# Moving the first edge windows to the GpSimd queue and reordering the prologue on SP, ScalarE and VectorE

A Trainium2 kernel in raw Bass, reviewed for correctness before it was run.

## The reference

~~~python
import numpy as np
import jax
import jax.numpy as jnp
def _softmax(x, axis=-1):
    return jax.nn.softmax(x, axis=axis)
def _gelu(x):
    return jax.nn.gelu(x, approximate=True)
def _silu(x):
    return jax.nn.silu(x)
def _sigmoid(x):
    return jax.nn.sigmoid(x)
def _layernorm(x, axis=-1, eps=1e-05):
    m = jnp.mean(x, axis=axis, keepdims=True)
    v = jnp.var(x, axis=axis, keepdims=True)
    return (x - m) / jnp.sqrt(v + eps)
def _scatter_add(tgt, idx, src, axis=0):
    return tgt.at[idx].add(src)
def _segment_sum(src, seg, n):
    return jax.ops.segment_sum(src, seg, n)
kernel_name = 'mk_gps_d1_gnn_r8_13bfae'
def setup_inputs(seed: int=0):
    np.random.seed(seed)
    _w = jnp.asarray
    def _rec_inputs():
        import jax
        import jax.numpy as jnp
        _gk = jax.random.key(seed)
        x = -8.776e-05 + 1 * jax.random.normal(jax.random.fold_in(_gk, 1), (1250, 512), jnp.float32)
        _s = jax.random.randint(jax.random.fold_in(_gk, 2), (20000,), 0, 1250, jnp.int32)
        _d = jax.random.randint(jax.random.fold_in(_gk, 3), (20000,), 0, 1250, jnp.int32)
        _loop = jnp.arange(1250, dtype=jnp.int32)
        src = jnp.concatenate([_s, _d, _loop])
        dst = jnp.concatenate([_d, _s, _loop])
        _o = jnp.argsort(dst, stable=True)
        src = src[_o]
        dst = dst[_o]
        edge_attr_8 = jax.random.uniform(jax.random.fold_in(_gk, 11), (41250, 8), jnp.float32, 0.0, 0.999999)
        return (x, src, dst, edge_attr_8)
    x, src, dst, edge_attr_8 = _rec_inputs()
    def _L0_gnn_setup():
        import jax, jax.numpy as jnp
        import numpy as np
        N, E, D, H = (1250, 20000, 512, 8)
        HD = D // H
        SCALE = HD ** (-0.5)
        def _layernorm(x, g, b):
            mu = jnp.mean(x, axis=-1, keepdims=True)
            var = jnp.mean(jnp.square(x - mu), axis=-1, keepdims=True)
            return (x - mu) * jax.lax.rsqrt(var + 1e-05) * g + b
        key = jax.random.key(seed)
        ks = jax.random.split(key, 12)
        s = D ** (-0.5)
        return {'x': jax.random.normal(ks[0], (N, D), jnp.float32), 'edge_index': jax.random.randint(ks[1], (2, E), 0, N, jnp.int64), 'edge_weights': jax.random.uniform(ks[2], (E, H), jnp.float32), 'ln_g': jnp.ones((D,), jnp.float32), 'ln_b': jnp.zeros((D,), jnp.float32), 'Wq': jax.random.normal(ks[3], (D, D), jnp.float32) * s, 'bq': jnp.zeros((D,), jnp.float32), 'Wk': jax.random.normal(ks[4], (D, D), jnp.float32) * s, 'bk': jnp.zeros((D,), jnp.float32), 'Wv': jax.random.normal(ks[5], (D, D), jnp.float32) * s, 'bv': jnp.zeros((D,), jnp.float32), 'W1': jax.random.normal(ks[6], (D, D), jnp.float32) * s, 'b1': jnp.zeros((D,), jnp.float32), 'W2': jax.random.normal(ks[7], (D, D), jnp.float32) * s, 'b2': jnp.zeros((D,), jnp.float32)}
    _L0_gnn_all = _L0_gnn_setup()
    _L0_gnn_in = {k: v for k, v in _L0_gnn_all.items() if k in ('ln_g', 'ln_b', 'Wq', 'bq', 'Wk', 'bk', 'Wv', 'bv', 'W1', 'b1', 'W2', 'b2')}
    del _L0_gnn_all
    def _L0_mix_setup():
        import jax, jax.numpy as jnp
        import numpy as np
        B, S, DM = (4, 1024, 512)
        H = 8
        D = DM // H
        def _feature_map(t):
            return jax.nn.elu(t) + 1.0
        key = jax.random.key(seed)
        ks = jax.random.split(key, 9)
        s = 1.0 / np.sqrt(DM)
        x = jax.random.normal(ks[0], (B, S, DM), dtype=jnp.float32)
        Wq = jax.random.normal(ks[1], (DM, DM), dtype=jnp.float32) * s
        bq = jnp.zeros((DM,), dtype=jnp.float32)
        Wk = jax.random.normal(ks[2], (DM, DM), dtype=jnp.float32) * s
        bk = jnp.zeros((DM,), dtype=jnp.float32)
        Wv = jax.random.normal(ks[3], (DM, DM), dtype=jnp.float32) * s
        bv = jnp.zeros((DM,), dtype=jnp.float32)
        Wp = jax.random.normal(ks[4], (DM, DM), dtype=jnp.float32) * s
        bp = jnp.zeros((DM,), dtype=jnp.float32)
        return {'x': x, 'Wq': Wq, 'bq': bq, 'Wk': Wk, 'bk': bk, 'Wv': Wv, 'bv': bv, 'Wp': Wp, 'bp': bp}
    _L0_mix_all = _L0_mix_setup()
    _L0_mix_in = {k: v for k, v in _L0_mix_all.items() if k in ('Wq', 'bq', 'Wk', 'bk', 'Wv', 'bv', 'Wp', 'bp')}
    del _L0_mix_all
    def _L0_ffn_setup():
        import jax, jax.numpy as jnp
        import numpy as np
        MARK_AX = 0
        OPCODE_BASE = 16
        OP_SHL = OPCODE_BASE + 23
        OP_SHR = OPCODE_BASE + 24
        ALU_LO = 64
        ALU_HI = 80
        AX_CARRY_LO = 96
        OUTPUT_LO = 128
        OUTPUT_HI = 144
        B, SEQ, D = (8, 4096, 512)
        key = jax.random.key(seed)
        ks = jax.random.split(key, 6)
        x = jax.random.uniform(ks[0], (B, SEQ, D), dtype=jnp.float32) * 0.4
        mark = (jax.random.uniform(ks[1], (B, SEQ)) < 0.75).astype(jnp.float32)
        op_sel = jax.random.randint(ks[2], (B, SEQ), 0, 3)
        lo = jax.random.randint(ks[3], (B, SEQ), 0, 16)
        hi = jax.random.randint(ks[4], (B, SEQ), 0, 16)
        sa = jax.random.randint(ks[5], (B, SEQ), 0, 16)
        oh = lambda idx: jax.nn.one_hot(idx, 16, dtype=jnp.float32)
        x = x.at[..., MARK_AX].set(mark)
        x = x.at[..., OP_SHL].set((op_sel == 1).astype(jnp.float32))
        x = x.at[..., OP_SHR].set((op_sel == 2).astype(jnp.float32))
        x = x.at[..., ALU_LO:ALU_LO + 16].set(oh(lo))
        x = x.at[..., ALU_HI:ALU_HI + 16].set(oh(hi))
        x = x.at[..., AX_CARRY_LO:AX_CARRY_LO + 16].set(oh(sa))
        return {'x_bd': x}
    _L0_ffn_all = _L0_ffn_setup()
    _L0_ffn_in = {k: v for k, v in _L0_ffn_all.items() if k in ()}
    del _L0_ffn_all
    return {'x': x, 'src': src, 'dst': dst, 'edge_attr_8': edge_attr_8, 'L0_gnn_ln_g': _L0_gnn_in['ln_g'], 'L0_gnn_ln_b': _L0_gnn_in['ln_b'], 'L0_gnn_Wq': _L0_gnn_in['Wq'], 'L0_gnn_bq': _L0_gnn_in['bq'], 'L0_gnn_Wk': _L0_gnn_in['Wk'], 'L0_gnn_bk': _L0_gnn_in['bk'], 'L0_gnn_Wv': _L0_gnn_in['Wv'], 'L0_gnn_bv': _L0_gnn_in['bv'], 'L0_gnn_W1': _L0_gnn_in['W1'], 'L0_gnn_b1': _L0_gnn_in['b1'], 'L0_gnn_W2': _L0_gnn_in['W2'], 'L0_gnn_b2': _L0_gnn_in['b2'], 'L0_mix_Wq': _L0_mix_in['Wq'], 'L0_mix_bq': _L0_mix_in['bq'], 'L0_mix_Wk': _L0_mix_in['Wk'], 'L0_mix_bk': _L0_mix_in['bk'], 'L0_mix_Wv': _L0_mix_in['Wv'], 'L0_mix_bv': _L0_mix_in['bv'], 'L0_mix_Wp': _L0_mix_in['Wp'], 'L0_mix_bp': _L0_mix_in['bp']}
def reference(x, src, dst, edge_attr_8, L0_gnn_ln_g, L0_gnn_ln_b, L0_gnn_Wq, L0_gnn_bq, L0_gnn_Wk, L0_gnn_bk, L0_gnn_Wv, L0_gnn_bv, L0_gnn_W1, L0_gnn_b1, L0_gnn_W2, L0_gnn_b2, L0_mix_Wq, L0_mix_bq, L0_mix_Wk, L0_mix_bk, L0_mix_Wv, L0_mix_bv, L0_mix_Wp, L0_mix_bp):
    import jax
    import jax.numpy as jnp
    def _L0_gnn_ref(x, edge_index, edge_weights, ln_g, ln_b, Wq, bq, Wk, bk, Wv, bv, W1, b1, W2, b2):
        import jax, jax.numpy as jnp
        import numpy as np
        N, E, D, H = (1250, 20000, 512, 8)
        HD = D // H
        SCALE = HD ** (-0.5)
        def _layernorm(x, g, b):
            mu = jnp.mean(x, axis=-1, keepdims=True)
            var = jnp.mean(jnp.square(x - mu), axis=-1, keepdims=True)
            return (x - mu) * jax.lax.rsqrt(var + 1e-05) * g + b
        origin, destination = (edge_index[0], edge_index[1])
        x_norm = _layernorm(x, ln_g, ln_b)
        q = (x_norm @ Wq + bq).reshape(N, H, HD)
        k = (x_norm @ Wk + bk).reshape(N, H, HD)
        v = (x_norm @ Wv + bv).reshape(N, H, HD)
        scores = jnp.einsum('ehd,ehd->eh', q[origin], k[destination]) * SCALE
        ws = scores * edge_weights
        seg_max = jax.ops.segment_max(ws, origin, num_segments=N)
        seg_max = jnp.where(jnp.isfinite(seg_max), seg_max, 0.0)
        e = jnp.exp(ws - seg_max[origin])
        denom = jax.ops.segment_sum(e, origin, num_segments=N)
        att = e / (denom[origin] + 1e-16)
        weighted_values = att[:, :, None] * v[destination]
        values = jax.ops.segment_sum(weighted_values, origin, num_segments=N)
        values = values.reshape(N, D)
        values = (values @ W1 + b1) @ W2 + b2
        return x + values
    def _L0_mix_ref(x, Wq, bq, Wk, bk, Wv, bv, Wp, bp):
        import jax, jax.numpy as jnp
        import numpy as np
        B, S, DM = (4, 1024, 512)
        H = 8
        D = DM // H
        def _feature_map(t):
            return jax.nn.elu(t) + 1.0
        b, s, _ = x.shape
        q = _feature_map(x @ Wq + bq).reshape(b, s, H, D)
        k = _feature_map(x @ Wk + bk).reshape(b, s, H, D)
        v = (x @ Wv + bv).reshape(b, s, H, D)
        kv = jnp.einsum('bshd,bshe->bhde', k, v)
        z = 1.0 / jnp.einsum('bshd,bhd->bsh', q, k.sum(axis=1))
        out = jnp.einsum('bshd,bhde,bsh->bshe', q, kv, z)
        out = out.reshape(b, s, H * D)
        return out @ Wp + bp
    def _L0_ffn_ref(x_bd):
        import jax, jax.numpy as jnp
        import numpy as np
        MARK_AX = 0
        OPCODE_BASE = 16
        OP_SHL = OPCODE_BASE + 23
        OP_SHR = OPCODE_BASE + 24
        ALU_LO = 64
        ALU_HI = 80
        AX_CARRY_LO = 96
        OUTPUT_LO = 128
        OUTPUT_HI = 144
        B, SEQ, D = (8, 4096, 512)
        hot = x_bd > 0.5
        first16 = lambda off: jnp.argmax(hot[..., off:off + 16], axis=-1).astype(jnp.int32)
        lo = first16(ALU_LO)
        hi = first16(ALU_HI)
        sa = first16(AX_CARRY_LO)
        val = lo + 16 * hi
        shl = jnp.left_shift(val, sa) & 255
        shr = jnp.right_shift(val, sa)
        mark = hot[..., MARK_AX]
        is_shl = hot[..., OP_SHL]
        is_shr = jnp.logical_and(hot[..., OP_SHR], jnp.logical_not(is_shl))
        act_shl = jnp.logical_and(mark, is_shl)
        act_shr = jnp.logical_and(mark, is_shr)
        active = jnp.logical_or(act_shl, act_shr)
        res = jnp.where(act_shl, shl, jnp.where(act_shr, shr, 0))
        res = jnp.clip(res, 0, 255)
        rlo = res & 15
        rhi = res >> 4
        amp = 2.0 * active.astype(x_bd.dtype)
        add_lo = amp[..., None] * jax.nn.one_hot(rlo, 16, dtype=x_bd.dtype)
        add_hi = amp[..., None] * jax.nn.one_hot(rhi, 16, dtype=x_bd.dtype)
        out = x_bd.at[..., OUTPUT_LO:OUTPUT_LO + 16].add(add_lo)
        out = out.at[..., OUTPUT_HI:OUTPUT_HI + 16].add(add_hi)
        return out
    edge_index = jnp.stack([src, dst])
    xn = _layernorm(x, axis=-1)
    x = x + _L0_gnn_ref(xn, edge_index, edge_attr_8, L0_gnn_ln_g, L0_gnn_ln_b, L0_gnn_Wq, L0_gnn_bq, L0_gnn_Wk, L0_gnn_bk, L0_gnn_Wv, L0_gnn_bv, L0_gnn_W1, L0_gnn_b1, L0_gnn_W2, L0_gnn_b2) + _L0_mix_ref(xn[None], L0_mix_Wq, L0_mix_bq, L0_mix_Wk, L0_mix_bk, L0_mix_Wv, L0_mix_bv, L0_mix_Wp, L0_mix_bp)[0]
    x = x + _L0_ffn_ref(_layernorm(x, axis=-1)[None])[0]
    return x
_drawn_inputs = setup_inputs
def setup_inputs(seed=0):
    import zlib
    import numpy as np
    out = dict(_drawn_inputs(seed))
    spreads = {'L0_gnn_ln_g': (1.0, 0.2),
     'L0_gnn_ln_b': (0.0, 0.1),
     'L0_gnn_bq': (0.0, 0.8),
     'L0_gnn_bk': (0.0, 0.8),
     'L0_gnn_bv': (0.0, 0.1),
     'L0_gnn_b1': (0.0, 0.1),
     'L0_gnn_b2': (0.0, 0.1),
     'L0_mix_bq': (0.0, 2.0),
     'L0_mix_bk': (0.0, 2.0),
     'L0_mix_bv': (0.0, 0.1),
     'L0_mix_bp': (0.0, 0.1)}
    factors = {'L0_mix_Wq': 21.937, 'L0_mix_Wk': 8.0, 'L0_mix_Wv': 3.879}
    for name, (base, spread) in spreads.items():
        noise = np.random.default_rng([zlib.crc32(name.encode()), seed]).standard_normal(out[name].shape)
        drawn = base * np.exp(spread * noise) if base else spread * noise
        out[name] = jnp.asarray(drawn.astype(out[name].dtype))
    for name, factor in factors.items():
        out[name] = (out[name] * factor).astype(out[name].dtype)
    return out
~~~

## The kernel before

This version passed the check below.

Parts that the change does not touch are left out, as marked.

~~~python
import concourse.bass as bass
from concourse import mybir
from contextlib import ExitStack
F32 = mybir.dt.float32
BF16 = mybir.dt.bfloat16
I32 = mybir.dt.int32
U32 = mybir.dt.uint32
ALU = mybir.AluOpType
ACT = mybir.ActivationFunctionType
AX = mybir.AxisListType
N, D, H = 1250, 512, 8
HD = D // H
E = 41250
P = 128
NT = 10
NP = NT * P
LAST = N - (NT - 1) * P
KC = D // P
PIECES = ((0, 4), (4, 4), (8, 2))
HV = HD + 1
SCALE = HD ** -0.5
EPS = 1e-5
RNE = 12582912.0
QL = 125
CJ = 15
NCH = 22
CE = QL * CJ
HALO = 65
WIN = HALO + CJ
RING = 11
THIRDS = ((0, 6), (6, 15), (15, NCH))
X = 110
COLS = N + X
CELLS = NP * COLS
FAR = 4.0e6
EMPTY = 1.2345678
BIG = 2.0 ** 126
FLOOR = -9.0e37
SLOTS = 16
AHEAD = tuple(57 * k + 85 for k in range(NCH))
EDGE = tuple(min(a, N) for a in AHEAD[:-1]) + (COLS,)
PARTS = tuple(-(-(b - a) // 57) for a, b in zip((0,) + EDGE, EDGE))
GROUPS = ((0, 512), (512, 512), (1024, COLS - 1024))
READY = (10, 19, 22)
NW = 3 * NT
NU = NW * 4
GT = E // QL
SW = D + 2 * H
ND = NU // 2
NB = 7
ODD_ON_ACT = ((2,), (1, 2), ())
OVER_MASK = (((3, 1), (1, 1), (2, 0), (2, 1)), ((3, 1), (1, 1), (2, 0), (2, 1)), ((2, 0), (2, 1), (3, 1), (0, 0), (1, 0)))
FIN = ((0, 8), (8, 2))
# ... lines 54 to 64 left out
def lay_order(d):
    late = d // 2 >= 2 * NT
    if d % 2:
        order = ((1, 0), (0, 0), (0, 1), (1, 1))
    else:
        order = ((0, 0), (0, 1), (1, 1)) if late else ((1, 1), (0, 0), (0, 1))
    return [(2 * d + 2 + i, hh) for i, hh in order if d + 1 < ND and laid(2 * d + 2 + i, hh)]
def four(d):
# ... lines 73 to 84 left out
K_BEHIND = {("q", 1, 1): 0, ("k", 1, 0): 1, ("k", 1, 2): 2, ("v", 4): 3, ("v", 6): 4, ("v", 7): 5,
            ("q", 2, 3): 6, ("k", 2, 3): 7, ("v", 9): 8, ("mq", 0, 1): 9}
TAU = [("x", 0, k) for k in range(KC)] + [("x", 1, k) for k in range(KC)] + [("k", 0)]
TAU += [("x", 2, k) for k in range(KC)] + [("k", t) for t in range(1, NT)]
TAU_OF = {what: i for i, what in enumerate(TAU)}
PROJ = [("w1t", m) for m in range(KC)] + [("w12", m) for m in range(KC)] + [("parts",), ("ball",)]
# ... lines 91 to 101 left out
PROJ_OF = {what: i for i, what in enumerate(PROJ)}
USES = []
# ... lines 104 to 119 left out
USE_OF = {what: i for i, what in enumerate(USES)}
LAID = [x for d in range(ND) for x in lay_order(d)]
LAID_OF = {x: i for i, x in enumerate(LAID)}
def gps_layer(nc, x, src, dst, w_edge, ln_g, ln_b, Wq, bq, Wk, bk, Wv, bv, W1, b1, W2, b2,
              mWq, mbq, mWk, mbk, mWv, mbv, mWp, mbp, out):
    ctx = ExitStack()
    with ctx:
        ctx.enter_context(nc.allow_non_contiguous_dma(reason="columns of biases; rows of edges"))
        def sb(name, shape, dt=F32):
            return ctx.enter_context(nc.sbuf_tensor(name, shape, dt))
        def sem(name):
            return ctx.enter_context(nc.semaphore(name))
        def dram(name, shape):
            return nc.dram_tensor(name, shape, F32).ap()
# ... lines 134 to 137 left out
        XRES = sb("XRES", [P, NT, D])
        KT = sb("KT", [P, KC, N])
        QT = sb("QT", [P, KC, NP])
        V = sb("V", [P, NT, D])
        QMN = sb("QMN", [P, KC * NP])
        pay = sb("pay", [P, RING, CJ, H])
        idx = sb("idx", [P, NCH, CJ], U32)
        oc = sb("oc", [QL, NCH, CJ])
        dc = sb("dc", [QL, NCH, CJ])
        AR = sb("AR", [P, 21568])
        ident = sb("ident", [P, P])
# ... lines 149 to 153 left out
        lane = sb("lane", [P, 1])
        limits = sb("limits", [P, NCH])
        bias_row = [sb(f"bias_row{i}", [P, D]) for i in range(3)]
        cols = sb("cols", [P, 8, KC])
# ... lines 158 to 162 left out
        MV = sb("MV", [P, NT, 2])
# ... lines 164 to 177 left out
        MX = [sb(f"MX{g}", [P, NT, H]) for g in range(3)]
        DG = [sb(f"DG{g}", [P, NT, H]) for g in range(3)]
# ... lines 180 to 198 left out
        KM = [ar(13312 + 512 * i, 512) for i in range(2)]
        VM = [ar((14336, 19456)[i], 520).rearrange("p (h c) -> p h c", h=H) for i in range(2)]
# ... lines 201 to 204 left out
        KVW = ar(8192, 2048).rearrange("p (k n) -> p k n", k=KC)
        sWq, sWk, sWv = slot[0], slot[3], slot[2]
        sMq, sMk, sMv = slot[0], slot[3], slot[2]
        sMp = ar(14856, 2048).rearrange("p (k n) -> p k n", k=KC)
# ... lines 209 to 220 left out
        QM = QMN[:, :].rearrange("p (k n) -> p k n", k=KC)
        num = QMN[:, :].rearrange("p (t d) -> p t d", t=NT)
        key = QMN[0:QL, 0:NCH * WIN].rearrange("p (k w) -> p k w", w=WIN)
        r2B = QMN[:, 1760:3040]
        same = QMN[0:QL, 3040:3520].bitcast(BF16).rearrange("p (j h) -> p j h", j=CJ)
        loser = QMN[0:QL, 3520:3850].rearrange("p (k j) -> p k j", k=NCH)
        e1 = QMN[0:QL, 4000:4330]
        e2 = QMN[0:QL, 4330:4660]
        zeq = QMN[0:QL, 4330:4660].rearrange("p (k j) -> p k j", k=NCH)
        cell = QMN[0:QL, 4660:4990].rearrange("p (k j) -> p k j", k=NCH)
        oneslot = QMN[0:QL, 0:SLOTS * X].rearrange("p (s x) -> p s x", s=SLOTS)
        oc1 = QMN[0:QL, 4000:4160].rearrange("p (c s) -> p c s", c=NT)
# ... lines 233 to 236 left out
        adj = QMN[0:QL, 3056:3066]
        sW, dW = ([to[0:QL, m, 4 * P:4 * P + (b - a) * WIN].bitcast(I32).rearrange("p (k w) -> p k w", w=WIN)
                   for m, (a, b) in enumerate(THIRDS)] for to in (QT, KT))
        dtmp = QMN[0:QL, 4000:4330].rearrange("p (k j) -> p k j", k=NCH)
        wchk = V[0:QL, 4:10, :].rearrange("p t d -> p (t d)")[:, 0:330 * H].rearrange("p (t h) -> p t h", h=H)
        wide = [ar(a, 512) for a in (0, 512, 1024, 1536, 20544, 21056, 19520, 20032)]
        payf = pay[:, :, :, :].rearrange("p r j h -> p (r j h)")
        narrow = [ar(384 * i, 384) for i in range(5)] + [payf[:, 512:896], wide[6], payf[:, 896:1280]]
        PT = [[[half[2 * i + hh] for hh in range(2)] for i in range(4)] for half in (wide, wide, narrow)]
# ... lines 246 to 269 left out
        g_pen = ar(15076, QL, QL)
        g_eq = ar(15201, QL, QL)
        g_of, g_last = ar(15326, 1, QL), ar(15327, 1, QL)
        g_sc, g_ws, g_tm, g_mn = (ar(15328 + 8 * i, H, QL) for i in range(4))
        g_df, g_ex = (ar(15360 + 16 * i, 16, QL) for i in range(2))
        g_prod = ar(19520, 512)
        g_new = ar(20032, SW, QL)
        g_o, g_d, g_wi = (ar(20560 + i, 1, QL).bitcast(U32) for i in range(3))
        g_rec = ar(20563, H)
        g_init = ar(20571, SW)
        bank = [ctx.enter_context(nc.psum_tensor(f"bank{i}", [P, 512], F32)) for i in range(8)]
        s_const = sem("consts_ready")
        s_zt = sem("empty_tile_ready")
        s_pad = sem("pads_ready")
        s_edges = [sem(f"edges_loaded{i}") for i in range(3)]
        s_x = [sem(f"x_loaded{j}") for j in range(3)]
        s_xb = sem("x_loaded_first_half")
        s_xpad = sem("x_padded")
        s_col = sem("columns_loaded")
        s_colp = sem("columns_turned")
        s_cols = sem("columns_ready")
        s_row = sem("rows_loaded")
        s_w4 = [sem(f"weights_loaded{i}") for i in range(4)]
        s_mk_l, s_mv_l, s_mp_l, s_w1_l, s_w2_l = (sem(n) for n in (
            "mk_loaded", "mv_loaded", "mp_loaded", "w1_loaded", "w2_loaded"))
        s_empty = [sem(f"emptied{i}") for i in range(4)]
        s_pay = [sem(f"weights_of_edges{i}") for i in range(4)]
        s_idx = sem("cells_ready")
        s_sc = [sem(f"scattered{i}") for i in range(2)]
        s_lists = sem("losers_listed")
        s_wx = sem("loser_weights")
# ... lines 301 to 319 left out
        s_r2b = sem("gain2_row_ready")
        s_xn = sem("normed")
        s_res = sem("residual_ready")
        s_tt = sem("transposed")
# ... lines 324 to 388 left out
        block = ctx.enter_context(nc.Block())
        wv = lambda a: a.rearrange("(k p) n -> p k n", p=P)
        colv = lambda a: a.rearrange("(k p) -> p k", p=P)
        def view(ap, offset, dims):
            return bass.AP(tensor=ap.tensor, offset=offset, ap=[list(d) for d in dims])
        def scattered(eng, k):
            for i in range(2):
                n = (k + 1 - i) // 2
                if n > 0:
                    eng.wait_ge(s_sc[i], 16 * CJ * n)
        def taken(eng, what):
            r = PROJ_OF[what]
# ... lines 401 to 403 left out
        def read(what):
            return s_bk[USE_OF[what] % NB]
        def free(eng, what):
            r = USE_OF[what]
            if r >= NB:
                eng.wait_ge(s_bk[r % NB], r // NB)
        def gone(eng, what):
            r = USE_OF[what]
            eng.wait_ge(s_bk[r % NB], r // NB + 1)
        @block.sync
        def _(sp):
            tabz = w_tab.rearrange("(p r c) h -> p r (c h)", p=P, r=NT)
            wq = w_edge.rearrange("(k q j) h -> k q j h", k=NCH, q=QL)
            def load_windows(i):
                a, b = THIRDS[i]
                n = 0 if i else 1
                for e, to in ((src, sW), (dst, dW)):
                    sp.dma_start(to[i][:, n:, :], view(e, CE * (a + n) - HALO, ((CJ, QL), (CE, b - a - n), (1, WIN)))).then_inc(s_edges[i], 16)
            def load_first_chunk():
                sp.wait_ge(s_pad, 2)
                for e, to in ((src, sW), (dst, dW)):
                    sp.dma_start(to[0][5:QL, 0, :], view(e, 5 * CJ - HALO, ((CJ, QL - 5), (1, WIN)))).then_inc(s_edges[0], 16)
                    for q in range(5):
                        sp.dma_start(to[0][q:q + 1, 0, HALO - CJ * q:WIN], view(e, 0, ((1, 1), (1, CJ * (q + 1))))).then_inc(s_edges[0], 16)
            def empty(k):
                if k == 0:
                    sp.wait_ge(s_zt, 1)
                if k >= 4:
                    sp.wait_ge(s_empty[k % 4], emptied(k - 4))
                a = EDGE[k - 1] if k else 0
                n = (EDGE[k] - a) * H
                parts = PARTS[k]
                for i in range(parts):
                    b, m = a * H + n // parts * i, n // parts
                    sp.dma_start(tabz[:, :, b:b + m], ztile[:, 0:m].unsqueeze(1).to_broadcast([P, NT, m])).then_inc(s_empty[k % 4], 16)
            def load_weights_of_edges(k):
                if k > 4:
                    scattered(sp, max(k - RING + 1, (k - 3) * 5 // 8))
                sp.dma_start(pay[0:QL, k % RING, :, :], wq[k]).then_inc(s_pay[k % 4], 16)
            sp.dma_start(sW1[:, 0:2, :], wv(W1)[:, 0:2, :]).then_inc(s_w1_l, 16)
            sp.dma_start(sW2[:, 0:2, :], wv(W2)[:, 0:2, :]).then_inc(s_w2_l, 16)
            load_first_chunk()
            load_windows(0)
            for k in range(2):
                load_weights_of_edges(k)
                empty(k)
                if k == 0:
                    sp.dma_start(sWk, wv(Wk)).then_inc(s_w4[1], 16)
            load_windows(1)
            load_windows(2)
            sp.wait_ge(s_pr, PROJ_OF["parts",] + 1)
            sp.dma_start(wchk, w_edge.rearrange("(p t) h -> p t h", p=QL)).then_inc(s_chk, 16)
            load_weights_of_edges(2)
            empty(2)
            load_weights_of_edges(3)
            empty(3)
            for k in range(4, NCH):
                sp.wait_ge(s_pay[k % 4], 16 * (k // 4))
                load_weights_of_edges(k)
                empty(k)
            tabw = w_tab.rearrange("(t p c) h -> t p (c h)", p=P, c=COLS)
            def load_tile(w):
                g, c = w // NT, w % NT
                d0, n = GROUPS[g]
                if c == 0:
                    scattered(sp, READY[g])
                    if g == 2:
                        sp.wait_ge(s_xs, 16 * SLOTS)
                if w == 0:
                    sp.wait_ge(s_pr, PROJ_OF["den", 2] + 1)
                if w >= 2:
# ... lines 475 to 484 left out
                sp.dma_start(out[c0 * P:(NT - 1) * P, :].rearrange("(t p) d -> p t d", p=P), XRES[:, c0:NT - 1, :]).then_inc(s_out, 16)
                sp.dma_start(out[(NT - 1) * P:N, :], XRES[0:LAST, NT - 1, :]).then_inc(s_out, 16)
            sp.wait_ge(s_flag, 1)
            with sp.If(sp.value_load(flag[0:1, 0:1], min_val=0, max_val=P) > 0):
                scattered(sp, NCH - 1)
                sp.wait_ge(s_xs, 16 * SLOTS)
            for w in range(NW):
                load_tile(w)
            for i in range(2):
                sp.wait_ge(s_o, 4 * (i + 1))
                store_sides(4 * i, 4)
            store_last()
            sp.wait_ge(s_out, 16 * 7)
        @block.gpsimd
        def _(pool):
            pool.memset(ztile[:, :], EMPTY).then_inc(s_zt, 1)
            pool.memset(ident[:, :], 0.0).then_inc(s_const, 1)
            pool.memset(tri[:, :], 1.0).then_inc(s_const, 1)
            pool.memset(ones[:, :], 1.0).then_inc(s_const, 1)
            pool.memset(eps_c[:, :], EPS).then_inc(s_const, 1)
            pool.iota(iota_i[:, :], [[1250, 330]], base=1, channel_multiplier=0).then_inc(s_const, 1)
            pool.wait_ge(s_const, 5)
            pool.affine_select(out=ident[:, :], in_=ident[:, :], compare_op=ALU.not_equal, fill=1.0,
                               base=0, pattern=[[-1, P]], channel_multiplier=1).then_inc(s_const, 1)
            pool.affine_select(out=tri[:, :], in_=tri[:, :], compare_op=ALU.is_gt, fill=0.0,
                               base=0, pattern=[[1, QL]], channel_multiplier=-1).then_inc(s_const, 1)
            pool.tensor_copy(steps1250[:, :], iota_i[:, :]).then_inc(s_const, 1)
            pool.wait_ge(s_const, 8)
            pool.iota(iota_i[:, 0:P], [[1, P]], base=0, channel_multiplier=0).then_inc(s_const, 1)
            pool.iota(iota_i[:, P:P + NCH], [[57, NCH]], base=85, channel_multiplier=0).then_inc(s_const, 1)
            pool.iota(iota_i[:, 200:201], [[1, 1]], base=0, channel_multiplier=CJ).then_inc(s_const, 1)
            pool.wait_ge(s_const, 11)
            pool.tensor_copy(iota[:, :], iota_i[:, 0:P]).then_inc(s_const, 1)
            pool.tensor_copy(limits[:, :], iota_i[:, P:P + NCH]).then_inc(s_const, 1)
            pool.tensor_copy(lane[:, :], iota_i[:, 200:201]).then_inc(s_const, 1)
            for k in range(NCH):
                if k >= 2:
                    pool.wait_ge(s_sc[k % 2], 16 * CJ * (k // 2))
                pool.wait_ge(s_empty[k % 4], emptied(k))
                pool.wait_ge(s_pay[k % 4], 16 * (k // 4 + 1))
                pool.wait_ge(s_idx, k + 1)
                for j in range(CJ):
                    pool.indirect_dma_start(out=w_tab, out_offset=bass.IndirectOffsetOnAxis(ap=idx[:, k, j:j + 1], axis=0),
                                            in_=pay[:, k % RING, j, :], in_offset=None,
# ... lines 529 to 539 left out
            def general():
                pool.wait_ge(s_g0, 1)
                pool.dma_start(state.rearrange("(t p) c -> p t c", p=P), g_init.unsqueeze(1).to_broadcast([P, NT, SW])).then_inc(s_gw, 16)
                pool.dma_start(g_src, src.rearrange("(p t) -> p t", p=QL)).then_inc(s_gl, 16)
                pool.dma_start(g_dst, dst.rearrange("(p t) -> p t", p=QL)).then_inc(s_gl, 16)
                pool.dma_start(g_w, w_edge.rearrange("(p t) h -> p (t h)", p=QL)).then_inc(s_gl, 16)
                for c in range(NT):
# ... lines 547 to 578 left out
            for i in range(2):
                pool.wait_ge(s_sc[i], 16 * CJ * NCH // 2)
            pool.wait_ge(s_xs, 16 * SLOTS)
            pool.wait_ge(s_xd, 1)
# ... lines 583 to 601 left out
        def _(act):
            ch = Count(act, s_a)
            def load_x(j):
                t0, n = PIECES[j]
                full = n if j < 2 else n - 1
                act.dma_start(XRES[:, t0:t0 + full, :], x[t0 * P:(t0 + full) * P, :].rearrange("(t p) d -> p t d", p=P)).then_inc(s_x[j], 16)
                if j == 2:
                    act.wait_ge(s_xpad, 1)
                    act.dma_start(XRES[0:LAST, NT - 1, :], x[(NT - 1) * P:N, :]).then_inc(s_x[j], 16)
            act.dma_start(sW1[:, 2:4, :], wv(W1)[:, 2:4, :]).then_inc(s_w1_l, 16)
            act.dma_start(sW2[:, 2:4, :], wv(W2)[:, 2:4, :]).then_inc(s_w2_l, 16)
            act.dma_start(XRES[:, 0:2, :], x[0:2 * P, :].rearrange("(t p) d -> p t d", p=P)).then_inc(s_xb, 16)
            act.dma_start(XRES[:, 2:4, :], x[2 * P:4 * P, :].rearrange("(t p) d -> p t d", p=P)).then_inc(s_x[0], 16)
            for i, a in enumerate((ln_g, ln_b, bq, bk, mbq, b1, b2, mbp)):
                act.dma_start(crow[KC * i:KC * i + KC, :], a.rearrange("(k p) -> k p", p=P)).then_inc(s_col, 16)
            act.dma_start(sWq, wv(Wq)).then_inc(s_w4[0], 16)
            load_x(1)
            act.wait_ge(s_const, 5)
            act.activation(idle[0:1, 1:2], eps_c[0:1, :], ACT.Sqrt)
            def roots(j):
                t0, n = PIECES[j]
                act.wait_ge(s_mvr, t0 + n)
# ... lines 624 to 631 left out
            def gain_row(j):
                t0, n = PIECES[j]
                act.wait_ge(s_r2p, j + 1)
                act.activation(r2B[:, t0 * P:(t0 + n) * P], bank[6][:, 0:n * P], ACT.Copy).then_inc(s_r2b, 1)
            def take_x(j):
                t0, n = PIECES[j]
                for k in range(KC):
# ... lines 639 to 668 left out
            def take_k(j, m):
# ... lines 670 to 678 left out
                if ("k", j, m) in K_BEHIND:
                    k_rows(K_BEHIND["k", j, m])
            def copied(what, to):
                r = PROJ_OF[what]
                act.wait_ge(s_pr, r + 1)
                act.activation(to, bank[2 + r % 4][:, :], ACT.Copy).then_inc(s_pf[r % 4], 1)
            for m in range(KC):
                copied(("w1t", m), W1T[:, m, :])
            copied(("w12", 0), W12[:, 0, :])
            roots(0)
            for m in range(1, KC):
                copied(("w12", m), W12[:, m, :])
            gain_row(0)
            take_x(0)
            copied(("parts",), ball)
            fold_copy(0)
            roots(1)
            act.dma_start(sWv, wv(Wv)).then_inc(s_w4[2], 16)
            for i, a in enumerate((bv, mbk, mbv)):
                act.dma_start(bias_row[i][:, :], a.partition_broadcast(P)).then_inc(s_row, 16)
            load_x(2)
            residual(0)
            for j in range(3):
                take_q(j)
                if j == 0:
                    fold_copy(1)
                if j < 2:
                    gain_row(j + 1)
                    take_x(j + 1)
                if j == 2:
                    act.wait_ge(s_pr, PROJ_OF["q", 2, KC - 1] + 1)
                    act.dma_start(sMq, wv(mWq)).then_inc(s_w4[3], 16)
                if j == 1:
                    residual(2)
                for m in range(KC):
                    take_k(j, m)
                    if (j, m) == (0, 1):
                        roots(2)
                if j == 0:
                    residual(1)
                for t in ((), (3, 4, 5), (8,))[j]:
                    k_rows(t)
            act.wait_ge(s_pr, PROJ_OF["mq", 0, 0])
            act.dma_start(sMk, wv(mWk)).then_inc(s_mk_l, 16)
            act.dma_start(sMv, wv(mWv)).then_inc(s_mv_l, 16)
            act.dma_start(sMp, wv(mWp)).then_inc(s_mp_l, 16)
            act.mul(mqneg[:, :], cols[:, 4, :], -1.0).then_inc(s_a, 1)
            act.wait_ge(s_a, 1)
            def mix_q(j, m):
                t0, n = PIECES[j]
                r = PROJ_OF["mq", j, m]
                i = j * KC + m
                act.wait_ge(s_pr, r + 1)
# ... lines 732 to 797 left out
            def inverse(w):
                to = te_last if w == NW - 1 else te
                act.wait_ge(s_r, w - 2 * NT + 1)
                if w > 2 * NT:
                    act.wait_ge(s_rp, w - 2 * NT)
                act.activation(to.rearrange("p (h d) -> p h d", h=H), rd[:, w % 2, :].unsqueeze(2).to_broadcast([P, H, HD]), ACT.Copy).then_inc(s_rb, 1)
            def loser_k(w):
                act.wait_ge(s_kxp, w - 2 * NT + 1)
                act.activation(KTx[w % 2][:, :, :].rearrange("p k n -> p (k n)"), use(("l", w))[:, 0:KC * X], ACT.Copy).then_inc(read(("l", w)), 1)
            def root(b):
                c0, n = FIN[b]
                act.wait_ge(s_var, c0 + n)
                act.activation(lr[:, 0, c0:c0 + n], lmv[:, c0:c0 + n, 1], ACT.Sqrt, bias=eps_c[:, :]).then_inc(s_sqr, 1)
            def normed():
                act.wait_ge(s_lg, 2)
                for c in range(FIN[1][0], NT):
# ... lines 814 to 818 left out
            for d in range(ND):
                w, q = d // 2, d % 2
                late = w >= 2 * NT
                if q == 0:
# ... lines 823 to 835 left out
                    exps(2 * d + 1)
                else:
                    if 2 * NT <= w - 1:
                        inverse(w - 1)
# ... lines 840 to 859 left out
            root(1)
            normed()
        @block.tensor
        def _(pe):
# ... lines 864 to 893 left out
            def fold_parts(i):
                pe.wait_ge(s_w4[i], 16)
                if i:
                    pe.wait_ge(s_be, 1)
                parts(bank[7], 1, (sWq, sWk)[i]).then_inc(s_bp, 1)
            def fold_sum(i):
                pe.wait_ge((s_fq, s_fk)[i], 1)
# ... lines 901 to 903 left out
            def fold_row():
                pe.wait_ge(s_w4[2], 16)
                pe.wait_ge(s_be, 2)
                parts(bank[7], 1, sWv).then_inc(s_bp, 1)
# ... lines 908 to 999 left out
            def loser_flag():
                pe.wait_ge(s_viol, 1)
                pe.wait_ge(s_xd, 1)
                mm(bank[7][0:1, 64:65], viol[:, 0:1], ones[:, 0:1], start=True, stop=True).then_inc(s_flagp, 1)
            pe.wait_ge(s_w4[3], 16)
            def kv_sum(t):
                r = rows_of(t)
# ... lines 1007 to 1042 left out
            for j, (t0, n) in enumerate(PIECES):
# ... lines 1044 to 1048 left out
                for t in range(t0, t0 + n):
                    row_proj("mk", t, sMk, lambda k: xnT[:, k, t * P:(t + 1) * P])
                    row_proj("mv", t, sMv, lambda k: xnT[:, k, t * P:(t + 1) * P])
                    if t == 0:
                        bias_spread()
                    else:
                        kv_sum(t - 1)
            kv_sum(NT - 1)
# ... lines 1057 to 1118 left out
            def scores(d):
# ... lines 1120 to 1125 left out
                for p in (2 * q, 2 * q + 1):
# ... lines 1127 to 1132 left out
                    for hh in range(2):
                        if over[hh]:
                            pe.wait_ge(s_laid, LAID_OF[u, hh] + 1)
                        else:
                            free(pe, ("s", u, hh))
                    for hh in range(2):
# ... lines 1139 to 1161 left out
            def values(u):
# ... lines 1163 to 1166 left out
                if p == 0 and w >= 1:
                    if w - 1 < NT:
                        pe.wait_ge(s_vfa, w)
                    else:
                        pe.wait_ge(s_vfd, w - NT)
                bl = blocks(g)
                for i, (a, rws, t) in enumerate(bl):
                    for hh in range(2):
                        h = 2 * p + hh
                        v = V[0:rws, t, h * HD:(h + 1) * HD] if t is not None else KVx[c % 3][0:rws, D + h * HD:D + (h + 1) * HD]
                        last = mm(bank[7][64 * hh:64 * hh + 64, p * P:(p + 1) * P], v, PT[g][u % 4][hh][0:rws, i * P:(i + 1) * P],
                                  start=(i == 0), stop=(i == len(bl) - 1))
# ... lines 1179 to 1188 left out
            def inverse(w):
                pe.wait_ge(s_rb, w - 2 * NT + 1)
                free(pe, ("r", w))
                turn(te_last if w == NW - 1 else te, use(("r", w)), s_rp)
            def ffn(w):
                gone(pe, ("r", w))
                free(pe, ("y", w))
                for k in range(KC):
                    last = mm(use(("y", w)), (tb_last if w == NW - 1 else tb)[:, k * P:(k + 1) * P], W12[:, k, :], start=(k == 0), stop=(k == KC - 1))
                last.then_inc(s_y, 1)
            def loser_k(w):
# ... lines 1200 to 1225 left out
                    values(2 * d - 4)
                    values(2 * d - 3)
        @block.vector
        def _(dve):
            ch = Count(dve, s_d)
            v = nc.vector
            ch.link(v.memset(sW[0][0:5, 0, :], -1))
            v.memset(dW[0][0:5, 0, :], -1).then_inc(s_pad, 1)
            v.memset(pay[96:P, :, :, :], 0.0).then_inc(s_pad, 1)
            v.memset(XRES[96:P, NT - 1, :], 0.0).then_inc(s_xpad, 1)
            v.memset(idx[96:P, :, :], int(FAR))
            v.memset(viol[:, :], 0.0)
            v.memset(wx[:, :, :], 0.0)
            def edges(i):
                a, b = THIRDS[i]
                dve.wait_ge(s_edges[i], 32 if i else 16 * 14)
                v.tensor_copy(oc[:, a:b, :], sW[i][:, :, HALO:WIN])
                ch.link(v.tensor_copy(dc[:, a:b, :], dW[i][:, :, HALO:WIN]))
                v.scalar_tensor_tensor(out=key[:, a:b, :], in0=sW[i], scalar=float(N), in1=dW[i], op0=ALU.mult, op1=ALU.add)
                ch.link(v.scalar_tensor_tensor(out=cell[:, a:b, :], in0=oc[:, a:b, :], scalar=float(COLS), in1=dc[:, a:b, :], op0=ALU.mult, op1=ALU.add))
            def detect(k):
                span = view(key, key.offset + k * WIN + 1, (key.ap[0], (1, CJ), (1, HALO - 1)))
                ch.link(v.tensor_tensor(same, span, key[:, k, HALO:WIN].unsqueeze(2).to_broadcast([QL, CJ, HALO - 1]), ALU.is_equal))
                ch.link(v.tensor_reduce(loser[:, k, :], same, AX.X, ALU.max))
                v.scalar_tensor_tensor(out=idx[0:QL, k, :], in0=loser[:, k, :], scalar=FAR, in1=cell[:, k, :], op0=ALU.mult, op1=ALU.add).then_inc(s_idx, 1)
            def order_checks():
                for i, (c, d, op) in enumerate(((HALO - 1, WIN - 1, ALU.is_lt), (0, CJ, ALU.is_equal))):
                    for m, (a, b) in enumerate(THIRDS):
                        last = v.tensor_tensor(dtmp[:, a:b, :], dW[m][:, :, HALO:WIN], dW[m][:, :, c:d], op)
                    ch.link(last)
                    ch.link(v.tensor_reduce(viol[:, 1 + i:2 + i], dtmp, AX.XY, ALU.max))
                v.memset(idle[0:1, 0:1], 0.0).then_inc(s_ck, 1)
            def marker_check():
                dve.wait_ge(s_chk, 16)
                ch.link(v.tensor_scalar(zeq[:, :, :].rearrange("p k j -> p (k j)"), wchk[:, :, 0], EMPTY, None, ALU.is_equal))
                ch.link(v.tensor_reduce(viol[:, 6:7], zeq, AX.XY, ALU.max))
            def place_checks():
                ch.link(v.tensor_tensor(dtmp, dc[:, :, :], limits[0:QL, :].unsqueeze(2).to_broadcast([QL, NCH, CJ]), ALU.is_ge))
                ch.link(v.tensor_reduce(viol[:, 3:4], dtmp, AX.XY, ALU.max))
                for i in range(2):
                    ch.link(v.tensor_reduce(viol[:, 4 + i:5 + i], dc[:, READY[i]:NCH, :], AX.XY, ALU.min))
                    ch.link(v.tensor_scalar(viol[:, 4 + i:5 + i], viol[:, 4 + i:5 + i], float(GROUPS[i + 1][0]), None, ALU.is_lt))
            def moments(j):
                t0, n = PIECES[j]
                dve.wait_ge(s_xb if j == 0 else s_x[j], 32 if j == 2 else 16)
                for t in range(t0, t0 + n):
                    if t == 2:
# ... lines 1273 to 1283 left out
                ch.link(v.tensor_scalar(gain[:, a:b], r1[:, a:b], 1.0, None, ALU.add))
            def normed(j):
                t0, n = PIECES[j]
                if j:
# ... lines 1288 to 1292 left out
                v.reciprocal(r2[:, t0:t0 + n], sq[:, 1, t0:t0 + n]).then_inc(s_r2, 1)
            def take_x(j):
                t0, n = PIECES[j]
                if j == 2:
# ... lines 1297 to 1317 left out
            def ball_sum():
# ... lines 1319 to 1321 left out
                v.tensor_tensor(ballc[:, :], ballc[:, :], cols[:, 7, :], ALU.add).then_inc(s_pf[r % 4], 1)
            def take_v(t):
                r = PROJ_OF["v", t]
                dve.wait_ge(s_pr, r + 1)
                v.tensor_tensor(V[:, t, :], bank[2 + r % 4][:, :], bias_row[0][:, :], ALU.add).then_inc(s_pf[r % 4], 1)
            dve.wait_ge(s_const, 14)
            v.tensor_copy(identb[:, :], ident[:, :])
            ch.link(v.tensor_reduce(fourth[:, :], ident[:, :].rearrange("p (k h) -> p h k", k=KC)[:, 0:H, :], AX.X, ALU.add))
            moments(0)
            normed(0)
            dve.wait_ge(s_colp, 1)
            v.tensor_copy(cols[:, :, :].rearrange("p i k -> p (i k)"), bank[7][:, 32:32 + 8 * KC]).then_inc(s_cols, 1)
            dve.wait_ge(s_cols, 1)
            edges(0)
            detect(0)
            moments(1)
            take_x(0)
            ball_sum()
            fold_q()
            normed(1)
            for k in range(1, 5):
                detect(k)
            take_x(1)
            fold_k()
            moments(2)
            edges(1)
            edges(2)
            copy_parts()
            order_checks()
            fold_row()
            take_v(0)
            normed(2)
            take_v(1)
            detect(5)
            take_v(2)
            marker_check()
            take_v(3)
            for k in range(6, 11):
                detect(k)
            take_x(2)
            for k in range(11, 16):
                detect(k)
            for t in range(4, 8):
                take_v(t)
                detect(12 + t)
            for k in range(20, NCH):
                detect(k)
            place_checks()
            def whole(out_, in_, less, per):
                ch.link(v.tensor_scalar(out_, in_, -less, 1.0 / per, ALU.add, ALU.mult))
                ch.link(v.tensor_scalar(out_, out_, RNE, None, ALU.add))
                ch.link(v.tensor_scalar(out_, out_, RNE, None, ALU.subtract))
            flat = lambda a: a.rearrange("p k j -> p (k j)")
            ok, rest, pf, dl, ol, tc_, chn, ei, sl, bad = (lists[:, i, :] for i in range(10))
            def list_tops(i, c):
                ch.link(v.tensor_tensor(e1, flat(c[:, :, :]), steps1250[0:QL, :], ALU.add))
                ch.link(v.tensor_tensor(e1, e1, flat(loser), ALU.mult))
                ch.link(v.max(top[:, i, 0:8], e1))
                ch.link(v.match_replace(e2, top[:, i, 0:8], e1, 0.0))
                ch.link(v.max(top[:, i, 8:16], e2))
            def list_cells():
                ch.link(v.tensor_reduce(viol[:, 7:8], flat(loser), AX.X, ALU.add))
                ch.link(v.tensor_scalar(viol[:, 7:8], viol[:, 7:8], float(SLOTS), None, ALU.is_gt))
                ch.link(v.tensor_scalar(ok, top[:, 0, :], 0.5, None, ALU.is_gt))
# ... lines 1386 to 1390 left out
                ch.link(v.scalar_tensor_tensor(out=ol, in0=pf, scalar=-float(N), in1=rest, op0=ALU.mult, op1=ALU.add))
                whole(chn, pf, (CJ - 1) / 2, CJ)
                whole(tc_, ol, (P - 1) / 2, P)
                ch.link(v.scalar_tensor_tensor(out=ei, in0=chn, scalar=float(CE - CJ), in1=pf, op0=ALU.mult, op1=ALU.add))
                ch.link(v.tensor_scalar(ei, ei, lane[0:QL, 0:1], None, ALU.add))
                v.tensor_tensor(e_idx[:, :], ei, bad, ALU.add).then_inc(s_lists, 1)
# ... lines 1397 to 1424 left out
            list_tops(1, oc)
            take_v(8)
            list_cells()
            take_v(9)
            list_slots()
            list_columns()
# ... lines 1431 to 1583 left out
            def weighted(u, hh):
# ... lines 1585 to 1591 left out
                v.tensor_tensor_reduce(out=ws[g][u % 4][hh][:, 0:n], in0=use(("s", u, hh))[:, 0:n], in1=Wt[w % 2][:, 0:n, h],
                                       scale=1.0, scalar=MX[g - 1][:, c, h:h + 1] if g else FLOOR, op0=ALU.mult, op1=ALU.max,
                                       accum_out=MX[g][:, c, h:h + 1]).then_inc(read(("s", u, hh)), 1)
            def shift_of(u):
# ... lines 1596 to 1622 left out
            def rescaled(w):
# ... lines 1624 to 1626 left out
                if g == 1:
                    dve.wait_ge(s_vfa, c + 1)
                v.tensor_tensor(to, use(("f", w)), num[:, c, :], ALU.mult).then_inc(read(("f", w)), 1)
            def merged(w):
                g, c = w // NT, w % NT
                to = tm if g == 2 else num[:, c, :]
                gone(dve, ("f", w))
                dve.wait_ge(s_pv, 4 * w + 4)
                v.tensor_tensor(to, bank[7][:, :], to, ALU.add).then_inc(s_vfd, 1)
                dve.wait_ge(s_vfd, w - NT + 1)
            def scaled(w):
                dve.wait_ge(s_rp, w - 2 * NT + 1)
                if 2 * NT < w < NW - 1:
                    dve.wait_ge(s_y, w - 2 * NT)
                v.tensor_tensor(tb_last if w == NW - 1 else tb, use(("r", w)), tm, ALU.mult).then_inc(read(("r", w)), 1)
            def added(w):
                c = w - 2 * NT
# ... lines 1644 to 1769 left out
_INS = ['x', 'src', 'dst', 'edge_attr_8', 'L0_gnn_ln_g', 'L0_gnn_ln_b', 'L0_gnn_Wq', 'L0_gnn_bq', 'L0_gnn_Wk', 'L0_gnn_bk',
        'L0_gnn_Wv', 'L0_gnn_bv', 'L0_gnn_W1', 'L0_gnn_b1', 'L0_gnn_W2', 'L0_gnn_b2', 'L0_mix_Wq', 'L0_mix_bq',
        'L0_mix_Wk', 'L0_mix_bk', 'L0_mix_Wv', 'L0_mix_bv', 'L0_mix_Wp', 'L0_mix_bp']
_OUTS = [((N, D), 'float32')]
def kernel(**inputs):
# ... lines 1775 to 1780 left out
    for name in _INS:
        a = _np.ascontiguousarray(inputs[name])
        arrays[f"in_{name}_dram"] = a
        args.append(nc.dram_tensor(f"in_{name}_dram", a.shape, _mybir.dt.from_np(a.dtype), kind="ExternalInput").ap())
    for i, (shape, dtype) in enumerate(_OUTS):
        dt = _mybir.dt.from_np(_np.dtype(dtype))
        args.append(nc.dram_tensor(f"out_{i}_dram", shape, dt, kind="ExternalOutput").ap())
# ... lines 1788 to 1792 left out
~~~

## The change

The change aims to shorten the prologue of the graph layer. The edge windows of chunks 1 to 5 are issued from the GpSimd queue with their own semaphore, so they no longer queue behind the first chunk on SP. The remaining window loads are interleaved with the early weight loads and table emptying. ScalarE issues the last piece of x sooner and computes its square roots sooner. VectorE is resequenced so that transposed x, the losers of each chunk and the V tiles are ready nearer to when the other engines want them, with the validity checks pushed into later gaps.

~~~diff
--- before.py
+++ after.py
@@ -281,8 +281,9 @@
         s_const = sem("consts_ready")
         s_zt = sem("empty_tile_ready")
         s_pad = sem("pads_ready")
         s_edges = [sem(f"edges_loaded{i}") for i in range(3)]
+        s_win = sem("first_windows_loaded")
         s_x = [sem(f"x_loaded{j}") for j in range(3)]
         s_xb = sem("x_loaded_first_half")
         s_xpad = sem("x_padded")
         s_col = sem("columns_loaded")
@@ -415,11 +416,10 @@
             tabz = w_tab.rearrange("(p r c) h -> p r (c h)", p=P, r=NT)
             wq = w_edge.rearrange("(k q j) h -> k q j h", k=NCH, q=QL)
             def load_windows(i):
                 a, b = THIRDS[i]
-                n = 0 if i else 1
                 for e, to in ((src, sW), (dst, dW)):
-                    sp.dma_start(to[i][:, n:, :], view(e, CE * (a + n) - HALO, ((CJ, QL), (CE, b - a - n), (1, WIN)))).then_inc(s_edges[i], 16)
+                    sp.dma_start(to[i][:, :, :], view(e, CE * a - HALO, ((CJ, QL), (CE, b - a), (1, WIN)))).then_inc(s_edges[i], 16)
             def load_first_chunk():
                 sp.wait_ge(s_pad, 2)
                 for e, to in ((src, sW), (dst, dW)):
                     sp.dma_start(to[0][5:QL, 0, :], view(e, 5 * CJ - HALO, ((CJ, QL - 5), (1, WIN)))).then_inc(s_edges[0], 16)
@@ -442,22 +442,21 @@
                 sp.dma_start(pay[0:QL, k % RING, :, :], wq[k]).then_inc(s_pay[k % 4], 16)
             sp.dma_start(sW1[:, 0:2, :], wv(W1)[:, 0:2, :]).then_inc(s_w1_l, 16)
             sp.dma_start(sW2[:, 0:2, :], wv(W2)[:, 0:2, :]).then_inc(s_w2_l, 16)
             load_first_chunk()
-            load_windows(0)
-            for k in range(2):
-                load_weights_of_edges(k)
-                empty(k)
-                if k == 0:
-                    sp.dma_start(sWk, wv(Wk)).then_inc(s_w4[1], 16)
+            load_weights_of_edges(0)
+            empty(0)
+            sp.dma_start(sWk, wv(Wk)).then_inc(s_w4[1], 16)
+            load_weights_of_edges(1)
+            empty(1)
             load_windows(1)
+            load_weights_of_edges(2)
+            empty(2)
             load_windows(2)
+            load_weights_of_edges(3)
+            empty(3)
             sp.wait_ge(s_pr, PROJ_OF["parts",] + 1)
             sp.dma_start(wchk, w_edge.rearrange("(p t) h -> p t h", p=QL)).then_inc(s_chk, 16)
-            load_weights_of_edges(2)
-            empty(2)
-            load_weights_of_edges(3)
-            empty(3)
             for k in range(4, NCH):
                 sp.wait_ge(s_pay[k % 4], 16 * (k // 4))
                 load_weights_of_edges(k)
                 empty(k)
@@ -496,8 +495,11 @@
             store_last()
             sp.wait_ge(s_out, 16 * 7)
         @block.gpsimd
         def _(pool):
+            a, b = THIRDS[0]
+            for e, to in ((src, sW), (dst, dW)):
+                pool.dma_start(to[0][:, 1:, :], view(e, CE * (a + 1) - HALO, ((CJ, QL), (CE, b - a - 1), (1, WIN)))).then_inc(s_win, 16)
             pool.memset(ztile[:, :], EMPTY).then_inc(s_zt, 1)
             pool.memset(ident[:, :], 0.0).then_inc(s_const, 1)
             pool.memset(tri[:, :], 1.0).then_inc(s_const, 1)
             pool.memset(ones[:, :], 1.0).then_inc(s_const, 1)
@@ -691,30 +693,30 @@
             gain_row(0)
             take_x(0)
             copied(("parts",), ball)
             fold_copy(0)
-            roots(1)
+            load_x(2)
             act.dma_start(sWv, wv(Wv)).then_inc(s_w4[2], 16)
             for i, a in enumerate((bv, mbk, mbv)):
                 act.dma_start(bias_row[i][:, :], a.partition_broadcast(P)).then_inc(s_row, 16)
-            load_x(2)
+            roots(1)
             residual(0)
             for j in range(3):
                 take_q(j)
                 if j == 0:
                     fold_copy(1)
                 if j < 2:
                     gain_row(j + 1)
                     take_x(j + 1)
+                if j == 0:
+                    roots(2)
                 if j == 2:
                     act.wait_ge(s_pr, PROJ_OF["q", 2, KC - 1] + 1)
                     act.dma_start(sMq, wv(mWq)).then_inc(s_w4[3], 16)
                 if j == 1:
                     residual(2)
                 for m in range(KC):
                     take_k(j, m)
-                    if (j, m) == (0, 1):
-                        roots(2)
                 if j == 0:
                     residual(1)
                 for t in ((), (3, 4, 5), (8,))[j]:
                     k_rows(t)
@@ -1237,9 +1239,11 @@
             v.memset(viol[:, :], 0.0)
             v.memset(wx[:, :, :], 0.0)
             def edges(i):
                 a, b = THIRDS[i]
-                dve.wait_ge(s_edges[i], 32 if i else 16 * 14)
+                dve.wait_ge(s_edges[i], 32 if i else 16 * 12)
+                if i == 0:
+                    dve.wait_ge(s_win, 32)
                 v.tensor_copy(oc[:, a:b, :], sW[i][:, :, HALO:WIN])
                 ch.link(v.tensor_copy(dc[:, a:b, :], dW[i][:, :, HALO:WIN]))
                 v.scalar_tensor_tensor(out=key[:, a:b, :], in0=sW[i], scalar=float(N), in1=dW[i], op0=ALU.mult, op1=ALU.add)
                 ch.link(v.scalar_tensor_tensor(out=cell[:, a:b, :], in0=oc[:, a:b, :], scalar=float(COLS), in1=dc[:, a:b, :], op0=ALU.mult, op1=ALU.add))
@@ -1333,41 +1337,47 @@
             v.tensor_copy(cols[:, :, :].rearrange("p i k -> p (i k)"), bank[7][:, 32:32 + 8 * KC]).then_inc(s_cols, 1)
             dve.wait_ge(s_cols, 1)
             edges(0)
             detect(0)
+            take_x(0)
             moments(1)
-            take_x(0)
             ball_sum()
             fold_q()
             normed(1)
-            for k in range(1, 5):
+            for k in range(1, 4):
                 detect(k)
+            moments(2)
             take_x(1)
             fold_k()
-            moments(2)
+            detect(4)
+            detect(5)
+            normed(2)
             edges(1)
-            edges(2)
+            detect(6)
+            detect(7)
             copy_parts()
-            order_checks()
+            detect(8)
             fold_row()
             take_v(0)
-            normed(2)
+            edges(2)
             take_v(1)
-            detect(5)
+            order_checks()
             take_v(2)
-            marker_check()
+            detect(9)
             take_v(3)
-            for k in range(6, 11):
+            for k in range(10, 16):
                 detect(k)
             take_x(2)
-            for k in range(11, 16):
+            for k in range(16, 20):
                 detect(k)
-            for t in range(4, 8):
-                take_v(t)
-                detect(12 + t)
-            for k in range(20, NCH):
-                detect(k)
+            take_v(4)
+            detect(20)
+            take_v(5)
+            detect(21)
+            take_v(6)
             place_checks()
+            marker_check()
+            take_v(7)
             def whole(out_, in_, less, per):
                 ch.link(v.tensor_scalar(out_, in_, -less, 1.0 / per, ALU.add, ALU.mult))
                 ch.link(v.tensor_scalar(out_, out_, RNE, None, ALU.add))
                 ch.link(v.tensor_scalar(out_, out_, RNE, None, ALU.subtract))
~~~

## The check

The check is the build for the chip, then a run in the instruction-level simulator with its race detector on. The run must end, and the outputs must be finite and agree with the reference within bounds. The ways it can end:

A. it passes
B. a data race: two accesses to the same memory (SBUF, PSUM or DRAM) that nothing orders, a PSUM bank conflict among them
C. a semaphore race: a wait that different increments can meet, or an increment or clear that is not ordered with a wait and can change what the wait sees
D. deadlock or hang: instructions wait on each other for ever, whether the build finds the cycle, the simulator stops, or the run times out
E. NaN or inf turns up in an output or on the way
F. wrong values: finite, but they differ from the reference by more than the check allows
G. a read of memory that was never written or still holds another tile's data, or an access out of bounds
H. the build refuses the kernel: no space, an operand or instruction that the hardware rules do not allow, or a check of the builder such as low-precision accumulation
I. the chip stops the program with an error

## The review, before the run

**Semaphore counts.** `load_first_chunk` issues 2 × (1 + 5) = 12 DMAs on `s_edges[0]`, and `edges(0)` waits for `16 * 12`. The two GpSimd loads bring `s_win` to 32, and the wait is for 32. `s_edges[1]` and `s_edges[2]` receive two DMAs each, against a wait for 32. All of these match.

**New GpSimd loads.** They write `to[0][:, 1:, :]`. The -1 memset and the first-chunk loads touch only index 0, so dropping the `s_pad` wait is safe. The largest source index is 1810 + 15·124 + 1875·4 + 79 = 11249, below 41250. Both sides are int32, so there is no cast.

**Chunk order.** `THIRDS` is (0,6), (6,15), (15,22). `detect(0..5)` follow `edges(0)`, `detect(6..9)` follow `edges(1)`, and `detect(15)` onward follow `edges(2)`. `s_idx` still counts chunks in order.

**Window reuse in QT and KT.** `order_checks` still follows all three `edges` calls and still raises `s_ck`. It now stands behind `take_v(0)` and `take_v(1)`. The entries of `K_BEHIND` suggest that each piece projects q, k, then v. On that order V tiles 0 and 1 need nothing from piece 1's projections, and no cycle appears.

**Roots and moments.** `roots(2)` waits for ten moments. `moments(2)` now precedes `take_x(1)` on VectorE and needs `load_x(2)`, which is issued earlier and waits for an early memset. `normed(2)` follows `fold_k`. The order among the `moments` calls and among the `normed` calls is kept, so those counters keep their meaning.

**SP order.** For k below 4, `empty` and `load_weights_of_edges` wait at most for `s_zt`. Both later window loads are issued before the `s_pr` wait, so `edges(1)` and `edges(2)` cannot stall on it.

**The place of least trust: `marker_check` and V.** The marker data has no buffer of its own. It is `wchk = V[0:QL, 4:10, :]`, flattened to `330 * H` = 2640 floats. With 512 floats per tile, that is all of V tiles 4 to 8 plus 80 columns of tile 9.

The writer is SP's `sp.dma_start(wchk, ...).then_inc(s_chk, 16)`. The only visible wait on it is `dve.wait_ge(s_chk, 16)` inside `marker_check`.

Before the change, `marker_check` ran ahead of `take_v(3)`. That one wait therefore also ordered the DMA before every write to tiles 4 to 9. Now the sequence is `take_v(4)`, `detect(20)`, `take_v(5)`, `detect(21)`, `take_v(6)`, `place_checks()`, `marker_check()`, `take_v(7)`.

`take_v(4)` does `v.tensor_tensor(V[:, t, :], ...)` after waiting only for `s_pr`. PE's progress says nothing about the marker DMA. That DMA is issued after "parts", but its issue is not its completion: the Trainium skill's page "DMA: Bandwidth & Descriptors" says only the full semaphore increment shows that the data has landed. No other visible path leads from this DMA to VectorE before `take_v(4)`.

So the DMA write and the VectorE write cover the same 125 partitions × 512 floats of tile 4, unordered. Tiles 5 and 6 have the same conflict. On the chip a late DMA could leave edge weights in V.

There is also a logical loss. Three tiles hold 192 of the 330 edge rows per partition, and `marker_check` now compares V values with `EMPTY` for those. Those values almost never equal the marker, so `viol[:, 6:7]` stays 0 and ordinary outputs would probably match. The numerical comparison alone would miss the fault; the race detector should report it.

**Scratch.** `zeq` shares columns 4330:4660 with `e2`, and `dtmp` shares 4000:4330 with `e1`. All of these uses are on VectorE, before `list_tops`, and linked.

Chances: A 8%, B 83%, C 2%, D 4%, E 0.5%, F 1.5%, G 0.5%, H 0.4%, I 0.1%.

Forecast: B

## The result

The version failed with a data race.

~~~text
RaceCondition: Single-core race (core 0)
WRITE(V) without proper synchronization with prior op WRITE(V) that updates weights_to_check_loaded to 16, but this WRITE only waited on weights_to_check_loaded >= 0. The prior op is SDMA packets on HWDGE queue of SP (qSPDynamicHW) engines 0,1,2,3,4 (#28 on engine 0).
Prior Instruction I-83 :  SP DMACopy wait:S[projected]>=9 out=[dt.float32@V_set+2048:[[5120, 125], [1, 2640]]] in=[dt.float32@in_edge_attr_8_dram_set:[[2640, 125], [1, 2640]]] queue=qSPDynamicHW mode=Copy oob_is_err=True cce_op=AluOpType.bypass single_packet=False ant_dge_precooked=True  update:S[weights_to_check_loaded]+=16
Current Instruction I-8094 : DVE TensorTensor wait:S[projected]>=31 out=[dt.float32@V_set+2048:[[5120, 128], [1, 512]]] in=[dt.float32@bank4_set:[[512, 128], [1, 512]], dt.float32@bias_row0_set:[[512, 128], [1, 512]]] op=AluOpType.add  update:S[projection_taken2]++1
~~~

## The repair

A later version passed the same check. Against the failing version:

~~~diff
--- before.py
+++ after.py
@@ -1363,25 +1363,25 @@
             order_checks()
             take_v(2)
             detect(9)
             take_v(3)
             for k in range(10, 16):
                 detect(k)
             take_x(2)
             for k in range(16, 20):
                 detect(k)
+            marker_check()
             take_v(4)
             detect(20)
             take_v(5)
             detect(21)
             take_v(6)
             place_checks()
-            marker_check()
             take_v(7)
             def whole(out_, in_, less, per):
                 ch.link(v.tensor_scalar(out_, in_, -less, 1.0 / per, ALU.add, ALU.mult))
                 ch.link(v.tensor_scalar(out_, out_, RNE, None, ALU.add))
                 ch.link(v.tensor_scalar(out_, out_, RNE, None, ALU.subtract))
             flat = lambda a: a.rearrange("p k j -> p (k j)")
             ok, rest, pf, dl, ol, tc_, chn, ei, sl, bad = (lists[:, i, :] for i in range(10))
             def list_tops(i, c):
                 ch.link(v.tensor_tensor(e1, flat(c[:, :, :]), steps1250[0:QL, :], ALU.add))
~~~

## Which parts matter

Each of these was run through the same check:

- only the part of the repair at lines 1372 to 1372 (from `take_v(4)`) of the failing version: passed the check
- only the part of the repair at lines 1378 to 1378 (from `marker_check()`) of the failing version: failed with a data race, as before

## Why

**What collides.** The marker check has no buffer of its own. Its data is `wchk = V[0:QL, 4:10, :]...[:, 0:330 * H]`, which is 330 × 8 = 2640 floats per partition, beginning at tile 4 of V. A tile holds 512 floats, so the DMA covers tiles 4 to 8 and 80 floats of tile 9. In elements, tile 4 starts at 4 × 512 = 2048.

**Matching the message.** The prior write is SP's DMA into `V_set+2048:[[5120, 125], [1, 2640]]`. Its `wait:S[projected]>=9` is the SP wait on `PROJ_OF["parts",] + 1`, since four "w1t" and four "w12" entries precede "parts".

The current write is a DVE TensorTensor of 512 floats at the same offset, adding `bias_row0`. In the lines shown, only `take_v(4)` writes there with that bias. Its wait is `S[projected]>=31`, so r is 30. Then `bank[2 + r % 4]` is bank 4 and `s_pf[r % 4]` is number 2, as printed.

**The missing order.** The DMA signals `s_chk` (`weights_to_check_loaded`). In the lines shown, VectorE waits for it only inside `marker_check`, by `dve.wait_ge(s_chk, 16)`. Before the change this call stood ahead of `take_v(3)`, so the same wait also kept `take_v(4)` and later tiles behind the DMA.

The change moved the call behind `take_v(6)`. At `take_v(4)` VectorE had waited for no value of `s_chk`, which is the tool's "only waited on weights_to_check_loaded >= 0". The wait on `s_pr` follows PE's progress and does not cover the completion of SP's DMA.

`take_v(5)` and `take_v(6)` overlap the DMA in the same way. The report names `take_v(4)`, the first of the three in code order.

**A second loss from the same move.** Tiles 4 to 6 hold 1536 floats, or 192 of the 330 edge rows per partition. In the code's order VectorE writes V there before `marker_check`. If the DMA landed before those writes, the check would compare projected values with `EMPTY` for those rows instead of edge weights.

**The repair.** It calls `marker_check()` between `detect(19)` and `take_v(4)` and removes the later call. The wait now precedes every `take_v` write to tiles 4 to 9, and the check reads all 330 rows before they are overwritten. This is a cure: the ordering and the data are both restored.

**What the parts show.** Inserting the call before `take_v(4)` passes on its own, so that line removes the race. Deleting the later call on its own fails as before, since VectorE then waits for `s_chk` nowhere in the lines shown.

The deletion is still needed for the meaning of the check. With both calls, the second writes `viol[:, 6:7]` again from tiles that partly hold V, and so replaces the first result. The check passed that combination, so it does not exercise the difference; the reference's edge weights lie below 1.0 and the marker is 1.2345678.

The GpSimd window loads, the new `s_win`, the SP order, the moved `roots` and `load_x(2)`, and the other VectorE moves remain in the passing version. They have nothing to do with the fault.

**Not settled.** No run shows whether the failing version's numbers would have matched with the detector off.

## On a chip

Yes, it could do harm: only the full completion increment shows that a DMA has landed (the Trainium skill, "DMA: Bandwidth & Descriptors"), so a late marker DMA could write edge weights over V tiles 4 to 6. How likely that is, with the DMA released at `S[projected]>=9` and `take_v(4)` waiting for 31, is not shown. Even when the DMA lands early, the code makes the check read V values for 192 of 330 rows per partition, so a weight equal to the marker could go unseen there.

## The review in hindsight

The review was right, in the letter, the two instructions and the cause. The deciding step was to unfold the alias: "With 512 floats per tile, that is all of V tiles 4 to 8 plus 80 columns of tile 9." From there it listed which `take_v` calls now stood ahead of the only visible wait on `s_chk`, and saw that `take_v(4)` waits only for `s_pr`. The tool's two offsets of 2048 and its `>= 0` confirm both halves.

It also separated issue from completion of the DMA, which closes the tempting argument that PE's progress past "parts" would be order enough.

Its assumption that each piece projects q, k and then v rested on `K_BEHIND` alone. The message's `S[projected]>=31` agrees with it if each piece has four q and four k entries: ten entries up to "ball", twelve for q, k and v of piece 0, and eight for q and k of piece 1 put V tile 4 at index 30.

The claim that the outputs would probably have matched remains not run.

## What to carry to other kernels

When calls on one engine are reordered, look up every wait inside the moved call and ask which later instructions on that engine relied on it without naming it. A buffer that is a view of another tensor must be unfolded into that tensor's tiles, and each writer of those tiles checked against the DMA's own semaphore. Another engine's progress past the point where a DMA is issued does not show that it has landed; the full completion increment does.
